# A change to a kernel

A Trainium2 kernel in Tile for eight cores. Each change is traced through the code before it is run; then its result is given, and at the end why.

## The reference

~~~python
import numpy as np
import jax
import jax.numpy as jnp
def _softmax(x, axis=-1):
    return jax.nn.softmax(x, axis=axis)
def _gelu(x):
    return jax.nn.gelu(x, approximate=True)
def _silu(x):
    return jax.nn.silu(x)
def _sigmoid(x):
    return jax.nn.sigmoid(x)
def _layernorm(x, axis=-1, eps=1e-5):
    m = jnp.mean(x, axis=axis, keepdims=True)
    v = jnp.var(x, axis=axis, keepdims=True)
    return (x - m) / jnp.sqrt(v + eps)
def _scatter_add(tgt, idx, src, axis=0):
    return tgt.at[idx].add(src)
def _segment_sum(src, seg, n):
    return jax.ops.segment_sum(src, seg, n)
kernel_name = 'mk_conv_seq_d1_conv_nchw512_d5b107'
def setup_float32(seed: int = 0):
    np.random.seed(seed)
    _w = jnp.asarray
    def _rec_inputs():
        import jax
        import jax.numpy as jnp
        _gk = jax.random.key(0)
        x = 7.22e-05 + 1 * jax.random.normal(jax.random.fold_in(_gk, 1), (16, 512, 32, 32), jnp.float32)
        return x
    x = _rec_inputs()
    def _L0_conv_setup():
        import jax, jax.numpy as jnp
        import numpy as np
        NUM_HEADS = 8
        NUM_GROUPS = 32
        EPS = 1e-05
        def group_norm(x, scale, bias):
            b, c, t = x.shape
            xg = x.reshape(b, NUM_GROUPS, c // NUM_GROUPS, t)
            mean = xg.mean(axis=(2, 3), keepdims=True)
            var = xg.var(axis=(2, 3), keepdims=True)
            xn = ((xg - mean) * jax.lax.rsqrt(var + EPS)).reshape(b, c, t)
            return xn * scale[None, :, None] + bias[None, :, None]
        key = jax.random.key(0)
        ks = jax.random.split(key, 3)
        b, c, h, w = (16, 512, 32, 32)
        x = jax.random.normal(ks[0], (b, c, h, w), dtype=jnp.float32)
        gn_scale = jnp.ones((c,), jnp.float32)
        gn_bias = jnp.zeros((c,), jnp.float32)
        w_qkv = jax.random.normal(ks[1], (3 * c, c), jnp.float32) * c ** (-0.5)
        b_qkv = jnp.zeros((3 * c,), jnp.float32)
        w_proj = jax.random.normal(ks[2], (c, c), jnp.float32) * c ** (-0.5)
        b_proj = jnp.zeros((c,), jnp.float32)
        return {'x': x, 'gn_scale': gn_scale, 'gn_bias': gn_bias, 'w_qkv': w_qkv, 'b_qkv': b_qkv, 'w_proj': w_proj, 'b_proj': b_proj}
    _L0_conv_all = _L0_conv_setup()
    _L0_conv_in = {k: v for k, v in _L0_conv_all.items() if k in ('gn_scale', 'gn_bias', 'w_qkv', 'b_qkv', 'w_proj', 'b_proj', )}
    del _L0_conv_all
    return {
        "x": x,
        "L0_conv_gn_scale": _L0_conv_in["gn_scale"],
        "L0_conv_gn_bias": _L0_conv_in["gn_bias"],
        "L0_conv_w_qkv": _L0_conv_in["w_qkv"],
        "L0_conv_b_qkv": _L0_conv_in["b_qkv"],
        "L0_conv_w_proj": _L0_conv_in["w_proj"],
        "L0_conv_b_proj": _L0_conv_in["b_proj"],
    }
def reference_float32(x, L0_conv_gn_scale, L0_conv_gn_bias, L0_conv_w_qkv, L0_conv_b_qkv, L0_conv_w_proj, L0_conv_b_proj):
    import jax
    import jax.numpy as jnp
    def _L0_conv_ref(x, gn_scale, gn_bias, w_qkv, b_qkv, w_proj, b_proj):
        import jax, jax.numpy as jnp
        import numpy as np
        NUM_HEADS = 8
        NUM_GROUPS = 32
        EPS = 1e-05
        def group_norm(x, scale, bias):
            b, c, t = x.shape
            xg = x.reshape(b, NUM_GROUPS, c // NUM_GROUPS, t)
            mean = xg.mean(axis=(2, 3), keepdims=True)
            var = xg.var(axis=(2, 3), keepdims=True)
            xn = ((xg - mean) * jax.lax.rsqrt(var + EPS)).reshape(b, c, t)
            return xn * scale[None, :, None] + bias[None, :, None]
        b, c, h, w = x.shape
        t = h * w
        xf = x.reshape(b, c, t)
        xn = group_norm(xf, gn_scale, gn_bias)
        qkv = jnp.einsum('oc,bct->bot', w_qkv, xn) + b_qkv[None, :, None]
        dh = c // NUM_HEADS
        qkv = qkv.reshape(b * NUM_HEADS, 3 * dh, t)
        q, k, v = jnp.split(qkv, 3, axis=1)
        scale = dh ** (-0.25)
        logits = jnp.einsum('bct,bcs->bts', q * scale, k * scale)
        weight = jax.nn.softmax(logits.astype(jnp.float32), axis=-1).astype(logits.dtype)
        attn = jnp.einsum('bts,bcs->bct', weight, v)
        attn = attn.reshape(b, c, t)
        out = jnp.einsum('oc,bct->bot', w_proj, attn) + b_proj[None, :, None]
        return (xf + out).reshape(b, c, h, w)
    def _gn(v, G=32, eps=1e-5):
        B_, C_, H_, W_ = v.shape
        g = v.reshape(B_, G, C_ // G, H_, W_)
        m = jnp.mean(g, axis=(2, 3, 4), keepdims=True)
        s = jnp.var(g, axis=(2, 3, 4), keepdims=True)
        return ((g - m) / jnp.sqrt(s + eps)).reshape(v.shape)
    def _ln_c(v, eps=1e-6):
        m = jnp.mean(v, axis=1, keepdims=True)
        s = jnp.var(v, axis=1, keepdims=True)
        return (v - m) / jnp.sqrt(s + eps)
    def _ln_t(v, eps=1e-5):
        m = jnp.mean(v, axis=-1, keepdims=True)
        s = jnp.var(v, axis=-1, keepdims=True)
        return (v - m) / jnp.sqrt(s + eps)
    def _to_tokens(v):
        B_, C_, H_, W_ = v.shape
        return v.reshape(B_, C_, H_ * W_).transpose(0, 2, 1)
    def _from_tokens(t, like):
        B_, C_, H_, W_ = like.shape
        return t.transpose(0, 2, 1).reshape(B_, C_, H_, W_)
    x = _L0_conv_ref(x, L0_conv_gn_scale, L0_conv_gn_bias, L0_conv_w_qkv, L0_conv_b_qkv, L0_conv_w_proj, L0_conv_b_proj)
    return x
_drawn_inputs = setup_float32
def setup_float32(seed=0):
    import zlib
    import numpy as np
    out = dict(_drawn_inputs(seed))
    spreads = {'L0_conv_gn_scale': (1.0, 0.545),
     'L0_conv_gn_bias': (0.0, 0.1),
     'L0_conv_b_qkv': (0.0, 0.1),
     'L0_conv_b_proj': (0.0, 0.1)}
    factors = {}
    for name, (base, spread) in spreads.items():
        noise = np.random.default_rng([zlib.crc32(name.encode()), seed]).standard_normal(out[name].shape)
        drawn = base * np.exp(spread * noise) if base else spread * noise
        out[name] = jnp.asarray(drawn.astype(out[name].dtype))
    for name, factor in factors.items():
        out[name] = (out[name] * factor).astype(out[name].dtype)
    return out
def setup_inputs():
    return {k: jnp.asarray(v).astype(jnp.bfloat16) for k, v in setup_float32(0).items()}
def reference(**inputs):
    out = reference_float32(**{k: v.astype(jnp.float32) for k, v in inputs.items()})
    return jax.tree.map(lambda v: v.astype(jnp.bfloat16), out)
~~~

## The kernel

This version passes the check below.

~~~python
import contextlib
import numpy as np
import concourse.bass as bass
from concourse import mybir
from concourse.masks import make_identity
from concourse.replica_groups import get_cc_xor_peer_info
BF = mybir.dt.bfloat16
F32 = mybir.dt.float32
ALU = mybir.AluOpType
ACT = mybir.ActivationFunctionType
ENG = mybir.EngineType
PSUM = bass.MemoryType.PSUM
NCORE = 8
IMG = 2
C = 512
T = 1024
CT = 4
NT = 8
NP = 4
EPS = 1e-5
ARMS = 512
ROUNDS = [(0, 0, 512, False), (0, 512, 512, False), (1, 0, 512, False), (1, 512, 256, True), (1, 768, 256, True)]
AHEAD = 12
LO, HI = slice(0, 64), slice(64, 128)
HALF = (LO, HI)
def input_shard_spec():
    return {"x": (("core_a", "core_b", "hbm"), None, None, None)}
def sync_dep():
    return mybir.DependencyInfo(mybir.DependencyClass.Sync, mybir.DependencyReason.DATA)
def kernel(tc, ins, outs):
    nc = tc.nc
    x = ins["x"].rearrange("b c h w -> b c (h w)")
    wqkv, wproj = ins["L0_conv_w_qkv"], ins["L0_conv_w_proj"]
    out = outs[0].rearrange("b c h w -> b c (h w)")
    grp = np.kron(np.eye(8, dtype=np.float32), np.full((16, 16), 1.0 / 16, np.float32))
    grp_d = nc.inline_tensor(grp, name="grp_c")
    recv = nc.dram_tensor("recv_buf", [NCORE, IMG, C, T], BF)
    with contextlib.ExitStack() as st:
        pool = lambda *a, **k: st.enter_context(tc.tile_pool(*a, **k))
        const = pool(name="const", bufs=1)
        raw = pool(name="raw", bufs=1)
        big = pool(name="big", bufs=1)
        work = pool(name="work", bufs=2)
        ppool = pool(name="pp", bufs=AHEAD + 2)
        opool = pool(name="op", bufs=1)
        ps_s = pool(name="ps_s", bufs=2, space=PSUM)
        ps_1 = pool(name="ps_1", bufs=1, space=PSUM)
        recv_sb = {r: opool.tile([128, NCORE - 1, CT, n], BF, name=f"recv_sb{r}")
                   for r, (_, _, n, sb) in enumerate(ROUNDS) if sb}
        cc = st.enter_context(tc.collective(
            replica_groups=[list(range(NCORE))],
            shared_outs=[recv[:, :, :, :]] + [t[:] for t in recv_sb.values()], sems=len(ROUNDS)))
        st.enter_context(tc.manual_schedule(engines={ENG.PE, ENG.Activation, ENG.DVE, ENG.Pool, ENG.SP}))
        def relay(before, after):
            nop = nc.gpsimd.nop()
            tc.add_manual_dep(nop.ins, before.ins.name, sync_dep(), reason="row tiles share a bank")
            tc.add_manual_dep(after.ins, nop.ins.name, sync_dep(), reason="row tiles share a bank")
        x_sb = [big.tile([128, CT, T], BF, name=f"x{i}") for i in range(IMG)]
        xn = [big.tile([128, CT, T], BF, tag=("late" if i == 0 else "xn1"), name=f"xn{i}") for i in range(IMG)]
        wq_raw = raw.tile([128, NP, 3, C], BF, name="wq_raw")
        wp_raw = raw.tile([128, CT, C], BF, name="wp_raw")
        ident_f = raw.tile([128, 128], F32, name="ident_f")
        warm = raw.tile([128, 512], BF, name="warm")
        grp_sb = const.tile([128, 128], F32, name="grp")
        gam = const.tile([128, CT], BF, name="gam")
        bet = const.tile([128, CT], BF, name="bet")
        bqk = const.tile([128, 2, NP], BF, name="bqk")
        bv = const.tile([128, 8, 64], BF, name="bv")
        bp = const.tile([128, CT], BF, name="bp")
        xv = [x[i].rearrange("(ct p) t -> p ct t", p=128) for i in range(IMG)]
        wv = wqkv.rearrange("(j two t d) c -> j two d t c", j=NP, two=2, t=3)
        bq_v = ins["L0_conv_b_qkv"].rearrange("(j two t d) -> two d t j", j=NP, two=2, t=3)
        def load_w(j, eng):
            for two in range(2):
                eng.dma_start(out=wq_raw[HALF[two], j], in_=wv[j, two])
        nc.vector.memset(warm[:], 0.0)
        for ct in range(CT):
            nc.sync.dma_start(out=x_sb[0][:, ct, :], in_=xv[0][:, ct, :])
        load_w(0, nc.sync)
        nc.sync.dma_start(out=grp_sb[:], in_=grp_d[:, :])
        load_w(1, nc.sync)
        make_identity(nc, ident_f[:])
        nc.gpsimd.dma_start(out=gam[:], in_=ins["L0_conv_gn_scale"].rearrange("(ct p) -> p ct", p=128))
        nc.gpsimd.dma_start(out=bet[:], in_=ins["L0_conv_gn_bias"].rearrange("(ct p) -> p ct", p=128))
        for two in range(2):
            for t in (1, 0):
                nc.gpsimd.dma_start(out=bqk[HALF[two], t, :], in_=bq_v[two, :, t])
        nc.gpsimd.dma_start(out=bv[:], in_=ins["L0_conv_b_qkv"].rearrange("(o h t d) -> t o h d", o=1, t=3, d=64)[2].to_broadcast([128, 8, 64]))
        load_w(2, nc.sync)
        nc.sync.dma_start(out=x_sb[1][:], in_=xv[1])
        load_w(3, nc.sync)
        nc.sync.dma_start(out=wp_raw[:], in_=wproj.rearrange("(ot p) c -> p ot c", p=128))
        nc.gpsimd.dma_start(out=bp[:], in_=ins["L0_conv_b_proj"].rearrange("(ct p) -> p ct", p=128))
        ident = const.tile([128, 128], BF, name="ident")
        nc.vector.tensor_copy(ident[:], ident_f[:])
        mhalf = const.tile([128, CT], F32, name="mhalf")
        nc.gpsimd.memset(mhalf[:], -0.5)
        wT = big.tile([128, CT, NP, 3, 128], BF, name="wT")
        wpT = big.tile([128, CT, C], BF, name="wpT")
        class Norm:
            def __init__(self, i):
                self.i = i
                self.st = work.tile([128, CT, 2, 6], F32, tag="st", name="st")
                self.mv = work.tile([128, CT, 2], F32, tag="mv", name="mv")
            def stats(self, ct, halves=(0, 1)):
                for hf in halves:
                    nc.vector.bn_stats(self.st[:, ct, hf, :], x_sb[self.i][:, ct, hf * 512:hf * 512 + 512])
            def moments(self, cts):
                for ct in cts:
                    nc.vector.bn_aggr(self.mv[:, ct, :], self.st[:, ct])
                sq = work.tile([128, CT], F32, tag="sq0", name="sq0")
                sl = slice(cts[0], cts[-1] + 1, max(1, cts[-1] - cts[0]) if len(cts) == 2 else 1)
                nc.vector.tensor_tensor(sq[:, sl], self.mv[:, sl, 0], self.mv[:, sl, 0], ALU.mult)
                nc.vector.tensor_tensor(self.mv[:, sl, 1], self.mv[:, sl, 1], sq[:, sl], ALU.add)
            def group(self, psum_tile):
                nc.tensor.matmul(psum_tile, lhsT=grp_sb[:], rhs=self.mv[:].rearrange("p a b -> p (a b)"), start=True, stop=True)
                self.g = work.tile([128, CT, 2], F32, tag="g", name="g")
                nc.vector.tensor_copy(self.g[:].rearrange("p a b -> p (a b)"), psum_tile)
                sq = work.tile([128, CT], F32, tag="sq", name="sq")
                var = work.tile([128, CT], F32, tag="var", name="var")
                nc.vector.tensor_tensor(sq[:], self.g[:, :, 0], self.g[:, :, 0], ALU.mult)
                nc.vector.scalar_tensor_tensor(var[:], self.g[:, :, 1], EPS, sq[:], ALU.add, ALU.subtract)
                self.rstd = work.tile([128, CT], F32, tag="rstd", name="rstd")
                nc.gpsimd.tensor_tensor(self.rstd[:], var[:], mhalf[:], ALU.pow)
            def affine(self):
                self.a = work.tile([128, CT], F32, tag="ga", name="ga")
                nc.vector.tensor_tensor(self.a[:], self.rstd[:], gam[:], ALU.mult)
                self.b = work.tile([128, CT], F32, tag="gb", name="gb")
                nc.vector.tensor_tensor(self.b[:], self.g[:, :, 0], self.a[:], ALU.mult)
                nc.vector.tensor_tensor(self.b[:], bet[:], self.b[:], ALU.subtract)
            def apply(self, ct, act=False, c=slice(0, T)):
                i = self.i
                if act:
                    nc.scalar.activation(xn[i][:, ct, c], x_sb[i][:, ct, c], ACT.Identity, bias=self.b[:, ct:ct + 1], scale=self.a[:, ct:ct + 1])
                else:
                    nc.vector.tensor_scalar(xn[i][:, ct, c], x_sb[i][:, ct, c], self.a[:, ct:ct + 1], self.b[:, ct:ct + 1], ALU.mult, ALU.add)
        q = [big.tile([128, NP, T], BF, name=f"q{i}") for i in range(IMG)]
        k = [big.tile([128, NP, T], BF, name=f"k{i}") for i in range(IMG)]
        vT = [big.tile([128, NT, 8, 66], BF, name=f"v{i}") for i in range(IMG)]
        attn = [big.tile([128, NT, 8, 64], BF, name="attn0"), None]
        rden = const.tile([128, IMG, NT, 8], F32, name="rden")
        def one_bank(tag, shape, dt=F32, name="bank"):
            return ps_1.tile(shape, dt, tag=tag, name=name)
        def m_pair(shape, dt=F32, tag="m"):
            return [ps_1.tile(shape, dt, tag=f"{tag}{u}", name=f"{tag}{u}_ps") for u in range(2)]
        def warm_up(n):
            ps = one_bank("av1", [128, 512], name="warm_ps")
            for _ in range(n):
                nc.tensor.matmul(ps[:], lhsT=warm[:, 0:128], rhs=warm[:], start=True, stop=True)
        def w_tr_wide(j):
            ps = ps_s.tile([128, 3, CT, 128], BF, tag="s", name="ps_w")
            for t in (1, 0, 2):
                for ct in range(CT):
                    nc.tensor.transpose(ps[:, t, ct, :], wq_raw[:, j, t, ct * 128:ct * 128 + 128], ident[:])
            for t in (1, 0, 2):
                nc.scalar.copy(wT[:, :, j, t, :], ps[:, t])
        def evac_qk(i, typ, j, u, ps, act=False):
            dst = (q, k)[typ][i][:, j, u * 512:u * 512 + 512]
            if act:
                nc.scalar.activation(dst, ps[:], ACT.Identity, bias=bqk[:, typ, j:j + 1])
            else:
                nc.vector.tensor_scalar(dst, ps[:], bqk[:, typ, j:j + 1], None, ALU.add)
        def evac_v(i, j, u, ps):
            nc.vector.tensor_tensor(vT[i][:, 4 * u:4 * u + 4, 2 * j:2 * j + 2, 0:64],
                                    ps[:].rearrange("p s (h d) -> p s h d", d=64),
                                    bv[:, 2 * j:2 * j + 2, :].unsqueeze(1).to_broadcast([128, 4, 2, 64]), ALU.add)
        def qk_full(typ, u, tag, act):
            ps = one_bank(tag, [128, 512])
            for ct in range(CT):
                nc.tensor.matmul(ps[:], lhsT=wT[:, ct, 0, typ, :], rhs=xn[0][:, ct, u * 512:u * 512 + 512], start=ct == 0, stop=ct == CT - 1)
            evac_qk(0, typ, 0, u, ps, act)
        def v_full(u):
            ps = one_bank(f"m{u}", [128, 4, 128])
            for s in range(4):
                for ct in range(CT):
                    nc.tensor.matmul(ps[:, s, :], lhsT=xn[0][:, ct, (4 * u + s) * 128:(4 * u + s) * 128 + 128], rhs=wT[:, ct, 0, 2, :],
                                     start=(s == 0 and ct == 0), stop=(s == 3 and ct == CT - 1), skip_group_check=True)
            evac_v(0, 0, u, ps)
        class Swap:
            def __init__(self, shape, steps, evac, pre=None, tag="m"):
                self.shape, self.steps, self.evac, self.pre, self.tag = shape, steps, evac, pre, tag
                self.ps = None
            def phase(self, ph, part=0, parts=1):
                if ph == 0 and part == 0:
                    self.ps = m_pair(self.shape, tag=self.tag)
                    self.lists = [list(self.steps(u, self.ps[u])) for u in range(2)]
                n = len(self.lists[0])
                mm = None
                for idx in range(n * part // parts, n * (part + 1) // parts):
                    for hf in range(2):
                        u = hf ^ ph
                        o, lhsT, rhs = self.lists[u][idx]
                        mm = nc.tensor.matmul(o, lhsT=lhsT[HALF[hf]], rhs=rhs[HALF[hf]], start=(ph == 0 and idx == 0),
                                              stop=(ph == 1 and idx == n - 1), skip_group_check=True)
                        if ph == 1 and idx == 0 and hf == 0:
                            relay(self.last, mm)
                self.last = mm
                if ph == 1 and part == parts - 1:
                    for u in range(2):
                        self.evac(u, self.ps[u])
        def qk_task(i, typ, j):
            def steps(u, ps):
                for ct in range(CT):
                    yield ps[:], wT[:, ct, j, typ, :], xn[i][:, ct, u * 512:u * 512 + 512]
            return Swap([128, 512], steps, lambda u, ps: evac_qk(i, typ, j, u, ps))
        def v_task(i, j):
            def steps(u, ps):
                for s in range(4):
                    for ct in range(CT):
                        yield ps[:, s, :], xn[i][:, ct, (4 * u + s) * 128:(4 * u + s) * 128 + 128], wT[:, ct, j, 2, :]
            return Swap([128, 4, 128], steps, lambda u, ps: evac_v(i, j, u, ps))
        def tr_task(srcs, dst, cts=range(CT), act=()):
            def run():
                n = len(srcs)
                ps = m_pair([128, n, len(cts), 64], BF, tag="av")
                for a, src in enumerate(srcs):
                    for c, ct in enumerate(cts):
                        for u in range(2):
                            nc.tensor.transpose(ps[u][:, a, c, :], src[HALF[u], ct * 128:ct * 128 + 128], ident[HALF[u], HALF[u]])
                for u in range(2):
                    if u in act:
                        nc.scalar.copy(dst(u), ps[u][:])
                    else:
                        nc.vector.tensor_copy(dst(u), ps[u][:])
            return run
        def w_task(j):
            return tr_task([wq_raw[:, j, t] for t in range(3)], lambda u: wT[:, :, j, :, HALF[u]].rearrange("p ct t o -> p t ct o"))
        wp_task = tr_task([wp_raw[:, t] for t in range(CT)], lambda u: wpT[:].rearrange("p ct (t o) -> p t ct o", o=128)[:, :, :, HALF[u]])
        stage = {}
        attnT = {}
        pending = []
        def attn_tr(i, a, cts=range(CT), act=()):
            def run():
                if (i, a) not in attnT:
                    attnT[(i, a)] = work.tile([128, CT, 2, 128], BF, tag="attnT", name="attnT")
                t = attnT[(i, a)]
                srcs = [attn[i][:, 2 * a + b].rearrange("p h d -> p (h d)") for b in range(2)]
                tr_task(srcs, lambda u: t[:, cts[0]:cts[-1] + 1, :, HALF[u]].rearrange("p ct b t -> p b ct t"), cts, act)()
            return run
        def find_round(i, a):
            r = next(r for r, (ri, c0, n, _) in enumerate(ROUNDS) if ri == i and c0 <= a * 256 < c0 + n)
            if r not in stage:
                flat = opool.tile([128, CT * 512], BF, tag="stage", bufs=2, name="stage")
                stage[r] = flat[:, 0:CT * ROUNDS[r][2]].rearrange("p (ct t) -> p ct t", ct=CT)
            return r, a * 256 - ROUNDS[r][1]
        def proj_task(i, a):
            def steps(u, ps):
                for o in range(2):
                    for ct in range(CT):
                        yield ps[:, o, :], wpT[:, ct, (2 * u + o) * 128:(2 * u + o) * 128 + 128], attnT[(i, a)][:, ct].rearrange("p b t -> p (b t)")
            def evac(u, ps):
                r, off = find_round(i, a)
                for o in range(2):
                    ot = 2 * u + o
                    nc.vector.scalar_tensor_tensor(stage[r][:, ot, off:off + 256], ps[:, o, :], bp[:, ot:ot + 1],
                                                   x_sb[i][:, ot, a * 256:a * 256 + 256], ALU.add, ALU.add)
                if u == 1 and off + 256 == ROUNDS[r][2]:
                    pending.append(r)
            return Swap([128, 2, 256], steps, evac)
        def send(r):
            i, c0, n, sb = ROUNDS[r]
            nc.sync.dma_start(out=out[i].rearrange("(ot p) t -> p ot t", p=128)[:, :, c0:c0 + n], in_=stage[r])
            for arm in tc.SwitchCoreId([ENG.Pool, ENG.SP], n=ARMS):
                me = arm.logical % NCORE
                if me:
                    peer = get_cc_xor_peer_info(arm.logical, me, node_id_4=arm.node_id_4)
                    dst = recv_sb[r][:, me - 1] if sb else recv[me, i].rearrange("(ot p) t -> p ot t", p=128)[:, :, c0:c0 + n]
                    cc.remote_dma(dst, stage[r], remote_sem=cc.sems[r], pid=peer.peer_pid,
                                  routing_id=peer.peer_routing_id, dma_engine_mask=peer.peer_dma_mask)
                    continue
                inc = sum(bin(get_cc_xor_peer_info(arm.logical + s, s, node_id_4=arm.node_id_4).peer_dma_mask).count("1")
                          for s in range(1, NCORE))
                if r == 0:
                    cc.wait_entry_barrier(synchronizes=[recv[:, :, :, :]])
                if sb:
                    cc.wait_inc(cc.sems[r], inc, acquire=[recv_sb[r][:]])
                    for s in range(1, NCORE):
                        nc.sync.dma_start(out=out[IMG * s + i].rearrange("(ot p) t -> p ot t", p=128)[:, :, c0:c0 + n],
                                          in_=recv_sb[r][:, s - 1])
                else:
                    src = recv[1:NCORE, i, :, c0:c0 + n]
                    cc.wait_inc(cc.sems[r], inc, acquire=[src])
                    nc.sync.dma_start(out=out.rearrange("(r i) c t -> r i c t", i=IMG)[1:NCORE, i, :, c0:c0 + n], in_=src)
        order = [(0, j, a) for j in range(NP) for a in range(4)]
        order += [(1, j, a) for j in range(2) for a in range(3)]
        order += [(1, j, a) for j in range(2, NP) for a in range(2)]
        order += [(1, j, 2) for j in range(2, NP)] + [(1, j, 3) for j in range(NP)]
        NG = len(order)
        N = 4 * NG
        P = {}
        AV = {}
        nxt = [0]
        done = [0]
        def half(m):
            i, j, a = order[m // 4]
            return i, j, 2 * a + (m % 4) // 2, m % 2
        clock = [0.0]
        exp_end = {-2: 0.0, -1: 0.0}
        have = {(0, 0): 0.0}
        def pe(ns):
            clock[0] += ns
        def s_next(extra=False):
            m = nxt[0]
            if m >= N or m - done[0] > AHEAD:
                return
            i, j, tt, h = half(m)
            if have[(i, j)] > clock[0] and m - done[0] > 4:
                return
            if extra and exp_end[m - 2] + 60 > clock[0]:
                return
            nxt[0] += 1
            clock[0] = max(clock[0], exp_end[m - 2] + 60) + 264
            exp_end[m] = max(exp_end[m - 1], clock[0] + 180) + 960
            ps = ps_s.tile([128, 2, 4, 128], F32, tag="s", name="s_ps")
            for s in range(4):
                for u in range(2):
                    nc.tensor.matmul(ps[:, u, s, :], lhsT=k[i][HALF[u], j, (4 * h + s) * 128:(4 * h + s) * 128 + 128],
                                     rhs=q[i][HALF[u], j, tt * 128:tt * 128 + 128], start=s == 0, stop=s == 3, skip_group_check=True)
            P[m] = ppool.tile([128, 2, 4, 128], BF, tag="p", name="p")
            nc.scalar.activation(P[m][:], ps[:], ACT.Exp, scale=0.125)
        def av_run(g, seq):
            for hs, typ in seq:
                m = 4 * g + hs
                i, j, tt, h = half(m)
                mm = None
                for s in range(4):
                    for hf in range(2):
                        u = hf ^ typ
                        mm = nc.tensor.matmul(AV["ps"][u][:, hs // 2, :], lhsT=P[m][HALF[hf], u, s, :],
                                              rhs=vT[i][HALF[hf], 4 * h + s, 2 * j + u, 0:65],
                                              start=(hs == 0 and typ == 0 and s == 0), stop=(hs == 3 and typ == 0 and s == 3),
                                              skip_group_check=True)
                        if s == 0 and hf == 0 and typ != AV["typ"]:
                            relay(AV["mm"], mm)
                            AV["typ"] = typ
                AV["mm"] = mm
                pe(132)
        def normalise(g):
            i, j, a = order[g]
            rd = [rden[:, i, 2 * a:2 * a + 2, 2 * j + u] for u in range(2)]
            for u in range(2):
                nc.vector.reciprocal(rd[u], AV["ps"][u][:, :, 64])
            for u in range(2):
                nc.vector.tensor_tensor(attn[i][:, 2 * a:2 * a + 2, 2 * j + u, :], AV["ps"][u][:, :, 0:64],
                                        rd[u].unsqueeze(2).to_broadcast([128, 2, 64]), ALU.mult)
        n0, n1 = Norm(0), Norm(1)
        junk = work.tile([128, T], BF, tag="junk", name="junk")
        n0.stats(0)
        n0.moments((0,))
        n0.stats(2)
        nc.scalar.activation(junk[:], x_sb[0][:, 1, :], ACT.Square, scale=1.0 / 32, accum_out=n0.mv[:, 1, 1:2])
        nc.scalar.activation(junk[:], x_sb[0][:, 1, :], ACT.Identity, scale=1.0 / 1024, accum_out=n0.mv[:, 1, 0:1])
        n0.stats(3)
        n0.moments((2, 3))
        warm_up(20)
        w_tr_wide(0)
        n0.group(one_bank("m0", [128, 2 * CT])[:])
        n0.affine()
        w_tr_wide(1)
        warm_up(6)
        for hf in range(2):
            for ct in range(CT):
                n0.apply(ct, act=ct == 3, c=slice(hf * 512, hf * 512 + 512))
        for i in range(IMG):
            nc.gpsimd.memset(vT[i][:, :, :, 64:65], 1.0)
        qk_full(1, 0, "m0", False)
        qk_full(0, 0, "m1", True)
        qk_full(1, 1, "av0", False)
        s_next()
        qk_full(0, 1, "av1", False)
        s_next()
        v_full(0)
        v_full(1)
        s_next()
        W = {(i, j): [qk_task(i, 1, j), qk_task(i, 0, j), v_task(i, j)] for i in range(IMG) for j in range(NP)}
        slots = []
        for ij in [(0, 1), (0, 2), (0, 3), (1, 0), (1, 1)]:
            slots += [(t, ij if n == 1 else None) for n, t in enumerate(W[ij])]
        PJ = lambda i, a: (proj_task(i, a), None)
        (k2, q2, v2), (k3, q3, v3) = W[(1, 2)], W[(1, 3)]
        slots += [(k2, None), PJ(0, 0), PJ(0, 1), (q2, (1, 2)), (v2, None), (k3, None), (q3, (1, 3)), (v3, None),
                  PJ(0, 2), PJ(0, 3), None, PJ(1, 0), PJ(1, 1), PJ(1, 2)]
        slots += [None] * (NG - len(slots))
        have = {ij: 1e12 for ij in W}
        have[(0, 0)] = 0.0
        between = {0: w_task(2), 1: w_task(3), 2: wp_task}
        after_a = {1 + ct: (lambda ct=ct: n1.stats(ct)) for ct in range(CT)}
        for g, t in [(15, (0, 0)), (16, (0, 1)), (22, (0, 2)), (23, (0, 3)), (25, (1, 0)), (26, (1, 1)), (27, (1, 2))]:
            between[g] = attn_tr(*t)
        def g1():
            n1.moments((0, 1, 2, 3))
            n1.group(one_bank("av0", [128, 2 * CT])[:])
        def g2():
            n1.affine()
            n1.apply(0)
            n1.apply(1)
        def g3():
            n1.apply(2)
            n1.apply(3)
        between[5] = g1
        after_a[6] = g2
        after_a[7] = g3
        F = {"typ": 0}
        def f_steps(u, srcs):
            for o in range(2):
                ot = 2 * u + o
                for c in srcs:
                    if c == "x":
                        yield F["ps"][u][:, o, :], ident, x_sb[1][:, ot, 768:1024]
                    else:
                        yield F["ps"][u][:, o, :], wpT[:, c, ot * 128:ot * 128 + 128], attnT[(1, 3)][:, c].rearrange("p b t -> p (b t)")
        def f_phase(typ, srcs, first=False):
            if first:
                F["ps"] = m_pair([128, 2, 256])
            lists = [list(f_steps(u, srcs)) for u in range(2)]
            mm = None
            for idx in range(len(lists[0])):
                for hf in range(2):
                    u = hf ^ typ
                    o, lhsT, rhs = lists[u][idx]
                    mm = nc.tensor.matmul(o, lhsT=lhsT[HALF[hf]], rhs=rhs[HALF[hf]], start=first and idx == 0, stop=False, skip_group_check=True)
                    if idx == 0 and hf == 0 and typ != F["typ"]:
                        relay(F["last"], mm)
                        F["typ"] = typ
            F["last"] = mm
            pe(132 * len(lists[0]))
        filler = {(NG - 2, 0): lambda: f_phase(0, ("x", 0, 1), first=True), (NG - 2, 1): lambda: f_phase(1, ("x", 0, 1)),
                  (NG - 1, 0): lambda: f_phase(1, (2,)), (NG - 1, 1): lambda: f_phase(0, (2,))}
        between[NG - 3] = attn_tr(1, 3, range(2))
        between[NG - 2] = attn_tr(1, 3, range(2, 3))
        task = None
        clock[0] = exp_end[2] - 1500
        for g in range(NG):
            if order[g][0] == 1 and attn[1] is None:
                attn[1] = big.tile([128, NT, 8, 64], BF, tag="late", name="attn1")
            done[0] = 4 * g
            if task:
                task[0].phase(1, 0, 2)
                pe(530)
            s_next()
            if task:
                task[0].phase(1, 1, 2)
                pe(530)
                if task[1]:
                    have[task[1]] = clock[0] + 1500
            if g in after_a:
                after_a[g]()
            AV["ps"] = m_pair([128, 2, 65], tag="av")
            AV["typ"] = 0
            av_run(g, [(0, 0), (1, 0)])
            s_next()
            if (g, 0) in filler:
                filler[(g, 0)]()
            av_run(g, [(0, 1), (1, 1)])
            s_next(extra=True)
            av_run(g, [(2, 1), (3, 1)])
            s_next()
            if (g, 1) in filler:
                filler[(g, 1)]()
            av_run(g, [(2, 0), (3, 0)])
            normalise(g)
            task = slots[g]
            while pending:
                send(pending.pop(0))
            if task:
                task[0].phase(0)
                pe(1060)
            else:
                s_next(extra=True)
            s_next()
            if g in between:
                between[g]()
                pe(280)
            if not task:
                s_next(extra=True)
        attn_tr(1, 3, range(3, 4), act=(1,))()
        r, off = find_round(1, 3)
        t = attnT[(1, 3)][:, 3].rearrange("p b t -> p (b t)")
        for u in range(2):
            for o in range(2):
                ot = 2 * u + o
                nc.tensor.matmul(F["ps"][u][:, o, :], lhsT=wpT[:, 3, ot * 128:ot * 128 + 128], rhs=t, start=False, stop=o == 1, skip_group_check=True)
            for o in range(2):
                ot = 2 * u + o
                dst = stage[r][:, ot, off:off + 256]
                if u:
                    nc.scalar.activation(dst, F["ps"][u][:, o, :], ACT.Identity, bias=bp[:, ot:ot + 1])
                else:
                    nc.vector.tensor_scalar(dst, F["ps"][u][:, o, :], bp[:, ot:ot + 1], None, ALU.add)
        send(r)
~~~

## The check

Each version is built for the chip and then run in the instruction-level simulator with its race detector on. The run must end, and the outputs must be finite and agree with the reference within bounds. A version can fail by a data race, a semaphore race, a deadlock, NaN or inf, wrong values, a read of memory that it has not written, or a refusal by the build. The simulator fills memory that was never written with NaN and refuses most reads of bytes that still belong to an earlier tile. Tile gives a tile its slot at its first write; tiles of one tag take their slots in the order in which the code first writes them, while other ready work may be reordered; a deadlock over slots is found when the kernel is built.

## Change 1, to the kernel above

~~~diff
--- before.py
+++ after.py
@@ -19,7 +19,8 @@
 NP = 4
 EPS = 1e-5
 ARMS = 512
-ROUNDS = [(0, 0, 512, False), (0, 512, 512, False), (1, 0, 512, False), (1, 512, 256, True), (1, 768, 256, True)]
+ROUNDS = [(0, 0, 512, False), (0, 512, 512, False), (1, 0, 256, False), (1, 256, 256, False),
+          (1, 512, 256, True), (1, 768, 256, True)]
 AHEAD = 12
 LO, HI = slice(0, 64), slice(64, 128)
 HALF = (LO, HI)
@@ -87,8 +88,9 @@
                 nc.gpsimd.dma_start(out=bqk[HALF[two], t, :], in_=bq_v[two, :, t])
         nc.gpsimd.dma_start(out=bv[:], in_=ins["L0_conv_b_qkv"].rearrange("(o h t d) -> t o h d", o=1, t=3, d=64)[2].to_broadcast([128, 8, 64]))
         load_w(2, nc.sync)
-        nc.sync.dma_start(out=x_sb[1][:], in_=xv[1])
         load_w(3, nc.sync)
+        for c in (slice(0, 2), slice(2, 4)):
+            nc.sync.dma_start(out=x_sb[1][:, c], in_=xv[1][:, c])
         nc.sync.dma_start(out=wp_raw[:], in_=wproj.rearrange("(ot p) c -> p ot c", p=128))
         nc.gpsimd.dma_start(out=bp[:], in_=ins["L0_conv_b_proj"].rearrange("(ct p) -> p ct", p=128))
         ident = const.tile([128, 128], BF, name="ident")
@@ -112,7 +114,7 @@
                 sl = slice(cts[0], cts[-1] + 1, max(1, cts[-1] - cts[0]) if len(cts) == 2 else 1)
                 nc.vector.tensor_tensor(sq[:, sl], self.mv[:, sl, 0], self.mv[:, sl, 0], ALU.mult)
                 nc.vector.tensor_tensor(self.mv[:, sl, 1], self.mv[:, sl, 1], sq[:, sl], ALU.add)
-            def group(self, psum_tile):
+            def group(self, psum_tile, act=False):
                 nc.tensor.matmul(psum_tile, lhsT=grp_sb[:], rhs=self.mv[:].rearrange("p a b -> p (a b)"), start=True, stop=True)
                 self.g = work.tile([128, CT, 2], F32, tag="g", name="g")
                 nc.vector.tensor_copy(self.g[:].rearrange("p a b -> p (a b)"), psum_tile)
@@ -121,7 +123,12 @@
                 nc.vector.tensor_tensor(sq[:], self.g[:, :, 0], self.g[:, :, 0], ALU.mult)
                 nc.vector.scalar_tensor_tensor(var[:], self.g[:, :, 1], EPS, sq[:], ALU.add, ALU.subtract)
                 self.rstd = work.tile([128, CT], F32, tag="rstd", name="rstd")
-                nc.gpsimd.tensor_tensor(self.rstd[:], var[:], mhalf[:], ALU.pow)
+                if act:
+                    std = work.tile([128, CT], F32, tag="std", name="std")
+                    nc.scalar.activation(std[:], var[:], ACT.Sqrt)
+                    nc.vector.reciprocal(self.rstd[:], std[:])
+                else:
+                    nc.gpsimd.tensor_tensor(self.rstd[:], var[:], mhalf[:], ALU.pow)
             def affine(self):
                 self.a = work.tile([128, CT], F32, tag="ga", name="ga")
                 nc.vector.tensor_tensor(self.a[:], self.rstd[:], gam[:], ALU.mult)
@@ -147,13 +154,15 @@
             ps = one_bank("av1", [128, 512], name="warm_ps")
             for _ in range(n):
                 nc.tensor.matmul(ps[:], lhsT=warm[:, 0:128], rhs=warm[:], start=True, stop=True)
+        w_ps = {}
         def w_tr_wide(j):
-            ps = ps_s.tile([128, 3, CT, 128], BF, tag="s", name="ps_w")
+            w_ps[j] = ps_s.tile([128, 3, CT, 128], BF, tag="s", name="ps_w")
             for t in (1, 0, 2):
                 for ct in range(CT):
-                    nc.tensor.transpose(ps[:, t, ct, :], wq_raw[:, j, t, ct * 128:ct * 128 + 128], ident[:])
-            for t in (1, 0, 2):
-                nc.scalar.copy(wT[:, :, j, t, :], ps[:, t])
+                    nc.tensor.transpose(w_ps[j][:, t, ct, :], wq_raw[:, j, t, ct * 128:ct * 128 + 128], ident[:])
+        def w_evac(j, ts):
+            for t in ts:
+                nc.scalar.copy(wT[:, :, j, t, :], w_ps[j][:, t])
         def evac_qk(i, typ, j, u, ps, act=False):
             dst = (q, k)[typ][i][:, j, u * 512:u * 512 + 512]
             if act:
@@ -179,7 +188,7 @@
         class Swap:
             def __init__(self, shape, steps, evac, pre=None, tag="m"):
                 self.shape, self.steps, self.evac, self.pre, self.tag = shape, steps, evac, pre, tag
-                self.ps = None
+                self.ps = self.key = None
             def phase(self, ph, part=0, parts=1):
                 if ph == 0 and part == 0:
                     self.ps = m_pair(self.shape, tag=self.tag)
@@ -256,7 +265,9 @@
                                                    x_sb[i][:, ot, a * 256:a * 256 + 256], ALU.add, ALU.add)
                 if u == 1 and off + 256 == ROUNDS[r][2]:
                     pending.append(r)
-            return Swap([128, 2, 256], steps, evac)
+            task = Swap([128, 2, 256], steps, evac)
+            task.key = (i, a)
+            return task
         def send(r):
             i, c0, n, sb = ROUNDS[r]
             nc.sync.dma_start(out=out[i].rearrange("(ot p) t -> p ot t", p=128)[:, :, c0:c0 + n], in_=stage[r])
@@ -283,7 +294,7 @@
                     nc.sync.dma_start(out=out.rearrange("(r i) c t -> r i c t", i=IMG)[1:NCORE, i, :, c0:c0 + n], in_=src)
         order = [(0, j, a) for j in range(NP) for a in range(4)]
         order += [(1, j, a) for j in range(2) for a in range(3)]
-        order += [(1, j, a) for j in range(2, NP) for a in range(2)]
+        order += [(1, j, a) for a in range(2) for j in range(2, NP)]
         order += [(1, j, 2) for j in range(2, NP)] + [(1, j, 3) for j in range(NP)]
         NG = len(order)
         N = 4 * NG
@@ -352,54 +363,59 @@
         nc.scalar.activation(junk[:], x_sb[0][:, 1, :], ACT.Identity, scale=1.0 / 1024, accum_out=n0.mv[:, 1, 0:1])
         n0.stats(3)
         n0.moments((2, 3))
+        spare = work.tile([128, 1], F32, tag="spare", name="spare")
+        nc.vector.memset(spare[:], 1.0)
+        nc.scalar.activation(spare[:], spare[:], ACT.Sqrt)
         warm_up(20)
         w_tr_wide(0)
-        n0.group(one_bank("m0", [128, 2 * CT])[:])
+        w_evac(0, (1,))
+        n0.group(one_bank("m0", [128, 2 * CT])[:], act=True)
         n0.affine()
         w_tr_wide(1)
-        warm_up(6)
+        w_evac(0, (0, 2))
+        w_evac(1, (1, 0, 2))
+        nc.scalar.activation(spare[:], spare[:], ACT.Exp)
+        w_tr_wide(2)
         for hf in range(2):
             for ct in range(CT):
                 n0.apply(ct, act=ct == 3, c=slice(hf * 512, hf * 512 + 512))
+        w_tr_wide(3)
         for i in range(IMG):
             nc.gpsimd.memset(vT[i][:, :, :, 64:65], 1.0)
         qk_full(1, 0, "m0", False)
+        w_evac(2, (1, 0, 2))
         qk_full(0, 0, "m1", True)
         qk_full(1, 1, "av0", False)
         s_next()
+        w_evac(3, (1, 0, 2))
+        v_full(0)
+        s_next()
+        v_full(1)
         qk_full(0, 1, "av1", False)
         s_next()
-        v_full(0)
-        v_full(1)
-        s_next()
         W = {(i, j): [qk_task(i, 1, j), qk_task(i, 0, j), v_task(i, j)] for i in range(IMG) for j in range(NP)}
+        PJ = lambda i, a: (proj_task(i, a), None)
+        seq = []
+        for ij in [(0, 1), (0, 2), (0, 3), (1, 0), (1, 1), (1, 2), (1, 3)]:
+            seq += [(t, ij if n == 1 else None) for n, t in enumerate(W[ij])]
+        seq[-2:-2] = [PJ(0, a) for a in range(4)]
+        extra = {3: None, 4: None, 6: None}
         slots = []
-        for ij in [(0, 1), (0, 2), (0, 3), (1, 0), (1, 1)]:
-            slots += [(t, ij if n == 1 else None) for n, t in enumerate(W[ij])]
-        PJ = lambda i, a: (proj_task(i, a), None)
-        (k2, q2, v2), (k3, q3, v3) = W[(1, 2)], W[(1, 3)]
-        slots += [(k2, None), PJ(0, 0), PJ(0, 1), (q2, (1, 2)), (v2, None), (k3, None), (q3, (1, 3)), (v3, None),
-                  PJ(0, 2), PJ(0, 3), None, PJ(1, 0), PJ(1, 1), PJ(1, 2)]
-        slots += [None] * (NG - len(slots))
-        have = {ij: 1e12 for ij in W}
-        have[(0, 0)] = 0.0
-        between = {0: w_task(2), 1: w_task(3), 2: wp_task}
-        after_a = {1 + ct: (lambda ct=ct: n1.stats(ct)) for ct in range(CT)}
-        for g, t in [(15, (0, 0)), (16, (0, 1)), (22, (0, 2)), (23, (0, 3)), (25, (1, 0)), (26, (1, 1)), (27, (1, 2))]:
-            between[g] = attn_tr(*t)
-        def g1():
-            n1.moments((0, 1, 2, 3))
-            n1.group(one_bank("av0", [128, 2 * CT])[:])
-        def g2():
-            n1.affine()
-            n1.apply(0)
-            n1.apply(1)
-        def g3():
-            n1.apply(2)
-            n1.apply(3)
-        between[5] = g1
-        after_a[6] = g2
-        after_a[7] = g3
+        for g in range(NG):
+            slots.append(seq.pop(0) if seq else None)
+            if g in extra:
+                extra[g] = seq.pop(0)
+        slots[24], slots[26], slots[28] = PJ(1, 0), PJ(1, 1), PJ(1, 2)
+        have.update({ij: 1e12 for ij in W if ij != (0, 0)})
+        between = {2: wp_task}
+        for g, t in enumerate(slots):
+            for i, a in [(0, 0), (0, 1), (0, 2), (0, 3), (1, 0), (1, 1), (1, 2)]:
+                if t and t[0].key == (i, a):
+                    between[g - 1] = attn_tr(i, a)
+        after_a = {0: lambda: n1.stats(0), 1: lambda: n1.stats(1), 2: lambda: (n1.stats(2), n1.stats(3)),
+                   3: lambda: n1.moments((0, 1, 2, 3)),
+                   4: lambda: (n1.affine(), n1.apply(0), n1.apply(1)), 5: lambda: (n1.apply(2), n1.apply(3))}
+        before_b = {3: lambda: n1.group(one_bank("m0", [128, 2 * CT])[:])}
         F = {"typ": 0}
         def f_steps(u, srcs):
             for o in range(2):
@@ -445,7 +461,11 @@
                     have[task[1]] = clock[0] + 1500
             if g in after_a:
                 after_a[g]()
-            AV["ps"] = m_pair([128, 2, 65], tag="av")
+            if g >= NG - 2:
+                wide = ps_s.tile([128, 2, 512], F32, tag="s", name="av_wide")
+                AV["ps"] = [wide[:, u, 0:130].rearrange("p (g c) -> p g c", c=65) for u in range(2)]
+            else:
+                AV["ps"] = m_pair([128, 2, 65], tag="av")
             AV["typ"] = 0
             av_run(g, [(0, 0), (1, 0)])
             s_next()
@@ -458,6 +478,8 @@
             if (g, 1) in filler:
                 filler[(g, 1)]()
             av_run(g, [(2, 0), (3, 0)])
+            if g in before_b:
+                before_b[g]()
             normalise(g)
             task = slots[g]
             while pending:
@@ -473,6 +495,16 @@
                 pe(280)
             if not task:
                 s_next(extra=True)
+            if g in extra:
+                t, ij = extra[g]
+                t.tag = "av"
+                t.phase(0)
+                pe(1060)
+                s_next(extra=True)
+                t.phase(1)
+                pe(1060)
+                if ij:
+                    have[ij] = clock[0] + 1500
         attn_tr(1, 3, range(3, 4), act=(1,))()
         r, off = find_round(1, 3)
         t = attnT[(1, 3)][:, 3].rearrange("p b t -> p (b t)")
~~~

### Trace

1. Inventory of the diff, in order.
 - `ROUNDS` grows from 5 to 6. Image 1's first 512 columns become rounds 2 and 3 of 256, so `sems=len(ROUNDS)` is 6 and the SBUF receivers are rounds 4 and 5.
 - The load of `x_sb[1]` moves after `load_w(3)` and splits in two.
 - `group` gains a Sqrt path with a tile `std`.
 - `w_tr_wide` splits into transposes and `w_evac`; `w_ps` uses PSUM tag "s".
 - `Swap.key` is added and `proj_task` sets it.
 - `order` interleaves pairs 2 and 3 of image 1.
 - The prologue is reordered: `spare` is added, all four weight blocks are transposed there, and `warm_up(6)` goes.
 - `slots`, `extra`, `between`, `after_a` and `before_b` are rebuilt.
 - The last two groups put AV in a "s" tile, `av_wide`.
 - Extra tasks run with tag "av".

2. Rounds. `find_round(1, 0)` gives r=2 (0<=0<256) and `find_round(1, 1)` gives r=3. a=2 and a=3 give 4 and 5. Each `proj_task` evac of image 1 ends with off 0 and `off + 256 == ROUNDS[r][2]`, so rounds 2 to 4 are sent from there; round 5 is sent by the closing `send(r)`. Rounds 2 and 3 write disjoint columns of `recv` and wait on `cc.sems[2]` and `cc.sems[3]` separately, so no increment meets another round's wait. `stage` has 2 slots: r4 reuses r2's after its sends, r5 reuses r3's, and Tile's release carries that wait. `recv_sb` keeps its sizes.

3. New operands. `nc.scalar.activation(std[:], var[:], ACT.Sqrt)` reads SBUF fp32. `var` comes from DVE just before it and includes EPS, so it is positive; `nc.vector.reciprocal` then writes `rstd` before `affine`. The Trainium skill's ScalarE page recommends the Sqrt and VectorE reciprocal pair for rsqrt, and its measured sqrt error is tiny beside bf16. `spare` is set to 1.0 before Sqrt, then Exp gives e: finite. The SBUF growth is 128 bytes per partition.

4. Do four transposed blocks fit in two "s" slots? w0 takes slot A and w1 slot B. `w_tr_wide(2)` needs A, whose last reader is `w_evac(0, (0, 2))`, written earlier. `w_tr_wide(3)` needs B, freed by `w_evac(1, (1, 0, 2))`, also earlier. The first `s_next` needs a slot freed by `w_evac(2, ...)`, before it; the second can take the slot that the first one's Exp frees, and `w_evac(3, ...)`, between the two, frees the other.
 Could ACT and PE wait in a circle? ACT's Sqrt waits for DVE's `var`, which waits for the group matmul, which stands on PE before `w_tr_wide(1)`. w2 on PE waits for ACT copies that need only w0. No cycle. Each tile is 3072 bytes, two banks; four "s" banks plus m0, m1, av0, av1 make 8.

5. Prologue reads. m=0 and m=2 use k half 0 and q columns below 256; m=1 needs k half 1, written by `qk_full(1, 1, "av0", False)` before it. q half 1 is first needed at a=2, and `qk_full(0, 1, "av1", False)` precedes the loop. There are three `s_next` calls, so `exp_end[2]` exists. `have` starts with (0, 0), and `update` fills the rest before the main loop.

6. Task list. `seq` holds 21 tasks, with four projections inserted before the last two: 25. g=0..2 take indices 0..2; g=3 takes 3 and 4, g=4 takes 5 and 6, g=5 takes 7, g=6 takes 8 and 9; from g=7 the index is g+3. Thus PJ(0,0..3) sit at g=16..19, q(1,3) at 20, v(1,3) at 21. The first image 1 task is index 9, at g=6 as an extra; `n1.apply` finishes at `after_a[5]`, so `xn[1]` is ready. `n1.group` in `before_b[3]` follows the moments in `after_a[3]`; its m0 bank was evacuated by the task phase at the top of g=3.

7. Are q, k, v ready for the new order? Groups 22..27 are (1,2,0), (1,3,0), (1,2,1), (1,3,1), (1,2,2), (1,3,2). Pair (1,3) first runs at g=23, m=92. Its q is evacuated at the top of g=21 and v at the top of g=22. The bypass in `have[(i, j)] > clock[0] and m - done[0] > 4` opens for m=92 only at done=88, g=22, after q. At g=21 the distance is 8, so it holds until `have` is set. Earlier pairs of image 1 finish several groups ahead.

8. Projections. `between` places attn_tr(0,a) at g=15..18, image 0 being complete at 15. Image 1: a=0 completes at 23 with `between[23]` and slot 24; a=1 at 25 with slot 26; a=2 at 27 with slot 28. a=3 channels 0 and 1 complete at 29, channel 2 at 30. `attnT` has two buffers: (1,3) at 29 needs (1,1) released, whose second phase is at g=27. wpT is made at g=2.

9. Extra tasks. Tag "av" is taken after `normalise`, so the two banks are free. `t.phase(0)` then `t.phase(1)` hit `relay(self.last, mm)` at index 0. That covers the row tiles switching banks, which the Trainium skill's PSUM page says software must order. The next AV tile waits for the evacuation.

10. `av_wide`: is the tail safe over two slots? Each u is 512 fp32, one full bank, so the row tiles stay apart and the relay on `AV["mm"]` remains. The 130 columns view as 2x65, matching `[:, hs // 2, :]`, with one start per bank.
 How many score tiles are left? The stall at (1,3) leaves `nxt` at 93 entering g=22, a lead of 5. From there about four are issued per group, leaving about 125 entering g=30: 125 before `av_wide`, then 126 and 127 while it is held.
 If slots rotated strictly, 127 would need `av_wide`'s slot, released only by `normalise(30)` behind it on PE: a deadlock. Tile allocates from the free pool, so 126 takes 125's slot after its exp and 127 takes 126's after its exp. Those exps need no later PE work. At g=31 no scores remain and the second wide tile takes a free slot.

11. Final block. `F["ps"]` takes m0 and m1 at g=30, after PJ(1,2) is evacuated at g=29. AV in "s" leaves av0 and av1 to the transposes. r=5's stage columns are written whole before `send(r)`.

12. Weighing. Every moved read has its writer earlier and no value path changes beyond Sqrt. The riskiest access is `wide = ps_s.tile([128, 2, 512], F32, tag="s", name="av_wide")` beside the last scores; free-pool slots and the exps that release them close it. A small risk lies in that allocator and in the sixth collective round, whose internals are not printed. The forecast is a pass.

Verdict before the run: it passes the check (chance of passing: 77 in 100).

### Result

The version passed the check.

## Why change 1 passed

A near version gave wrong values:

~~~text
AssertionError: relative error 2.279931e-01 > 2e-2
assert 0.2279931202037402 < 0.02
~~~

From that version to this one:

~~~diff
--- before.py
+++ after.py
@@ -295,5 +295,5 @@
         order = [(0, j, a) for j in range(NP) for a in range(4)]
         order += [(1, j, a) for j in range(2) for a in range(3)]
-        order += [(1, j, a) for j in range(2, NP) for a in range(2)]
+        order += [(1, j, a) for a in range(2) for j in range(2, NP)]
         order += [(1, j, 2) for j in range(2, NP)] + [(1, j, 3) for j in range(NP)]
         NG = len(order)
~~~

The easiest place to break is the transpose of `attn[1]` for the first projection of image 1. `slots[24]` holds `PJ(1, 0)`, so the loop over `slots` sets `between[23] = attn_tr(1, 0)`. That reads all eight heads of tokens 0 to 255. The writers are the groups (1,0,0), (1,1,0), (1,2,0) and (1,3,0).

With `for a in range(2) for j in range(2, NP)` those are groups 16, 19, 22 and 23. `normalise(23)` stands before `between[23]`, so the last heads are written in time.

The near version had `for j in range(2, NP) for a in range(2)`. Then (1,3,0) is group 24, and the transpose after group 23 reads heads 6 and 7 before `normalise(24)` writes them. Program order makes the late write a write-after-read, which Tile orders faithfully, so no race appears. The slot has tag "late", which `xn[0]` held before, so leftover finite values are the likely source; the message gives only `0.2279931202037402 < 0.02` and names no tile.

Only a=0 is hit: (1,3,1) is group 25 in both orders, and `attn_tr(1, 1)` runs after it. The deciding rule comes from the code: the hand-written slot numbers must follow the last group that writes each token block.

On a chip. No chip run of this version is shown, and a pass in the simulator leaves that open.

The trace in hindsight. The forecast was right. Step 8 decided it: "a=0 completes at 23 with `between[23]` and slot 24" recounts correctly, as do 25 with slot 26 and 27 with slot 28. Its margin is zero groups, which step 12 did not single out; it ranked `av_wide` as riskiest instead. Step 10 rested on estimates ("about four are issued per group", "about 125 entering g=30") and on how Tile picks a free slot, which the printed lines do not show. The pass settles that the build finds no deadlock there, and that the sixth round and the early reads of q, k and v hold in the simulator.

To carry over. When work is placed at fixed group numbers while the order of the groups is also edited, list for each consumer the last group that writes its input and compare it with the consumer's slot. A dependency tracker orders a read before a later write just as faithfully as after it.
